# A change to a kernel

A Trainium2 kernel in raw Bass for eight cores. Each change is traced through the code before it is run; then its result is given, and at the end why.

## The inputs

From the reference program:

~~~python
kernel_name = 'mk_prb_d1_jaxref_2048_a8fe0f'
def setup_inputs(seed: int = 0):
    np.random.seed(seed)
    _w = jnp.asarray
    def _L0_attn_setup():
        import jax, jax.numpy as jnp
        import numpy as np
        D_MODEL = 2048
        N_HEADS = 16
        D_K = D_MODEL // N_HEADS
        EPS = 1e-06
        key = jax.random.key(seed)
        ks = jax.random.split(key, 9)
        s = 1.0 / np.sqrt(D_MODEL)
        return {'x': jax.random.normal(ks[0], (4, 4096, D_MODEL), dtype=jnp.float32), 'Wq': jax.random.normal(ks[1], (D_MODEL, D_MODEL), dtype=jnp.float32) * s, 'bq': jnp.zeros((D_MODEL,), dtype=jnp.float32), 'Wk': jax.random.normal(ks[2], (D_MODEL, D_MODEL), dtype=jnp.float32) * s, 'bk': jnp.zeros((D_MODEL,), dtype=jnp.float32), 'Wv': jax.random.normal(ks[3], (D_MODEL, D_MODEL), dtype=jnp.float32) * s, 'bv': jnp.zeros((D_MODEL,), dtype=jnp.float32), 'Wo': jax.random.normal(ks[4], (D_MODEL, D_MODEL), dtype=jnp.float32) * s, 'bo': jnp.zeros((D_MODEL,), dtype=jnp.float32)}
    _L0_attn_in = _L0_attn_setup()
    def _L0_ffn_setup():
        import jax, jax.numpy as jnp
        import numpy as np
        HIDDEN = 2048
        INTER = 5504
        LUT_SIZE = 16
        def _ghost_linear(x, idx, lut):
            w = lut[idx]
            return jnp.einsum('bsh,oh->bso', x, w)
        key = jax.random.key(seed)
        k_x, k_lut, k_g, k_u, k_d = jax.random.split(key, 5)
        x = jax.random.normal(k_x, (2, 4096, HIDDEN), dtype=jnp.float32)
        lut = jax.random.normal(k_lut, (LUT_SIZE,), dtype=jnp.float32) * 0.02
        gate_idx = jax.random.randint(k_g, (INTER, HIDDEN), 0, LUT_SIZE, dtype=jnp.int32)
        up_idx = jax.random.randint(k_u, (INTER, HIDDEN), 0, LUT_SIZE, dtype=jnp.int32)
        down_idx = jax.random.randint(k_d, (HIDDEN, INTER), 0, LUT_SIZE, dtype=jnp.int32)
        return {'x': x, 'lut': lut, 'gate_idx': gate_idx, 'up_idx': up_idx, 'down_idx': down_idx}
    _L0_ffn_in = _L0_ffn_setup()
    _d = {
        "L0_attn_x": _L0_attn_in["x"],
        "L0_attn_Wq": _L0_attn_in["Wq"],
        "L0_attn_bq": _L0_attn_in["bq"],
        "L0_attn_Wk": _L0_attn_in["Wk"],
        "L0_attn_bk": _L0_attn_in["bk"],
        "L0_attn_Wv": _L0_attn_in["Wv"],
        "L0_attn_bv": _L0_attn_in["bv"],
        "L0_attn_Wo": _L0_attn_in["Wo"],
        "L0_attn_bo": _L0_attn_in["bo"],
        "L0_ffn_lut": _L0_ffn_in["lut"],
        "L0_ffn_gate_idx": _L0_ffn_in["gate_idx"],
        "L0_ffn_up_idx": _L0_ffn_in["up_idx"],
        "L0_ffn_down_idx": _L0_ffn_in["down_idx"],
    }
    _x0 = _d["L0_attn_x"]
    _d["L0_attn_x"] = jax.random.normal(jax.random.fold_in(jax.random.key(seed), 1), (2, 4096, 2048), dtype=_x0.dtype)
    del _x0
    return _d
~~~

## The kernel

This version passes the check below. Parts that the changes do not touch are left out, as marked.

~~~python
import contextlib
import numpy as np
import ml_dtypes
import concourse.bass as bass
import concourse.mybir as mybir
from concourse.bass_utils import run_bass_kernel_spmd
F32 = mybir.dt.float32
BF16 = mybir.dt.bfloat16
I8 = mybir.dt.int8
I32 = mybir.dt.int32
U16 = mybir.dt.uint16
U8 = mybir.dt.uint8
AF = mybir.ActivationFunctionType
ALU = mybir.AluOpType
D = 2048
H = 16
S = 4096
T = 1024
NT = 32
OT = 8
DC = 16
IC = 43
NG = 2 * IC
NK = 3 * IC
NU = 4 * NT
# ... lines 26 to 31 stand in the diff
    if u < 32:
        return u % 8, u // 8
    return 8 + (u - 32) // 4, (u - 32) % 4
def first_unit(t):
    return t if t < OT else 32 + 4 * (t - OT)
# ... lines 37 to 49 left out
    return PL0[k] + (m + 2, m + 1, m + 1 if m < VEC2 else m)[vec_pairs(k)]
VEC2 = 2
PL0 = [0]
for _k in range(NK):
# ... lines 54 to 66 stand in the diff
KS = 0
while PL0[KS + 2] <= PL_Q[-1]:
    KS += 2
PL_G = [PL_Q[-1] + 6 * (ic + 1) + (ic + 1) // 8 for ic in range(IC)]
# ... lines 71 to 76 left out
KA = tile_at(PL_A[NU - 7]) + 2
# ... lines 78 to 83 left out
def build():
    nc = bass.Bass("TRN2", target_bir_lowering=False, dynamic_dma_scratch_size=4096)
    xb = nc.dram_tensor("xb", [S, D], F32, kind="ExternalInput").ap()
    wk = nc.dram_tensor("wk", [4, 128, DC * 512], F32, kind="ExternalInput").ap()
    wv = nc.dram_tensor("wv", [4, 128, DC * 512], F32, kind="ExternalInput").ap()
    wq = nc.dram_tensor("wq", [4, 128, DC * 512], F32, kind="ExternalInput").ap()
# ... lines 90 to 95 left out
    lut16 = nc.dram_tensor("lut16", [1, 16], F32, kind="ExternalInput").ap()
    dkc = nc.dram_tensor("dkc", [128, NT], F32, kind="ExternalInput").ap()
    epc = nc.dram_tensor("epc", [128, OT], F32, kind="ExternalInput").ap()
    eye_in = nc.dram_tensor("eye_in", [128, 128], BF16, kind="ExternalInput").ap()
# ... lines 100 to 102 left out
    with es:
        def sb(stack, name, shape, dt):
            return stack.enter_context(nc.sbuf_tensor(name, shape, dt))
        def ps(name, shape, dt):
            return es.enter_context(nc.psum_tensor(name, shape, dt))
        def sem(name):
            return es.enter_context(nc.semaphore(name))
        eye_sb = sb(es, "eye_sb", [128, 128], BF16)
        ones_r = sb(es, "ones_r", [1, 128], BF16)
        lut_s = sb(es, "lut_s", [1, 16], F32)
        lut_b = sb(es, "lut_b", [1, 16], BF16)
        lutw = sb(es, "lutw", [128, 16], BF16)
# ... lines 115 to 120 left out
        dk_sb = sb(es, "dk_sb", [128, NT], F32)
        bq_sb = sb(es, "bq_sb", [128, H], F32)
        st6 = sb(es, "st6", [128, 4, 6], F32)
        mv = sb(es, "mv", [128, 2], F32)
        rstd = sb(es, "rstd", [128, 2], F32)
# ... lines 126 to 129 left out
        epc_sb = sb(es, "epc_sb", [128, OT], F32)
# ... lines 131 to 137 left out
        xown = sb(esO, "xown", [128, DC, T], BF16)
# ... lines 139 to 145 left out
        wk_bf = sb(esA, "wk_bf", [128, 4, DC, 512], BF16)
        wv_bf = sb(esA, "wv_bf", [128, 4, DC, 512], BF16)
        xt0 = sb(esA, "xt0", [128, D], F32)
        xn0 = sb(esA, "xn0", [128, D], BF16)
        xmid = [sb(esA, f"xmid{i}", [128, DC, 128], BF16) for i in range(2)]
        kbuf = [sb(esA, f"kbuf{i}", [128, 512], BF16) for i in range(2)]
        vbuf = [sb(esA, f"vbuf{i}", [128, 4, 129], BF16) for i in range(2)]
# ... lines 153 to 159 stand in the diff
        xn12 = [sb(esS, f"xn{i}", [128, D], BF16) for i in (1, 2)]
        esS.close()
        xts = [xt0] + xt12 + [xt3]
        xns = [xn0] + xn12
        esQ = contextlib.ExitStack()
        wq_bf = sb(esQ, "wq_bf", [128, 4, DC, 512], BF16)
# ... lines 166 to 190 left out
        kvb = [ps(f"kvb{i}", [128, 512], F32) for i in range(5)]
        pp = [ps(f"pp{i}", [128, 512], F32) for i in range(2)]
        with nc.psum_tensor("ps_t", [128, 8, 128], BF16) as ps_t:
            pass
        ps_o = ps("ps_o", [128, 512], F32)
        bank = kvb + pp
# ... lines 197 to 203 stand in the diff
        s_eye = sem("s_eye")
        s_dk = sem("s_dk")
        s_bq = sem("s_bq")
        s_bk0 = sem("s_bk0")
        s_bk = sem("s_bk")
        s_bv = sem("s_bv")
        s_ep = sem("s_ep")
        s_cst = sem("s_cst")
        s_lb = sem("s_lb")
# ... lines 213 to 218 stand in the diff
        s_wv = [sem(f"s_wv{i}") for i in range(4)]
        s_wq = [sem(f"s_wq{i}") for i in range(4)]
# ... lines 221 to 226 stand in the diff
        s_xb = sem("s_xb")
        s_xe = sem("s_xe")
        s_k = sem("s_k")
        s_v = sem("s_v")
        s_kv = sem("s_kv")
        s_ke = sem("s_ke")
        s_ve = sem("s_ve")
# ... lines 234 to 259 left out
        def x_slot(t):
            return t % 4 if t < OT else 0
        def x_round(t):
            return t // 4 + 1 if t < OT else 3 + (t - OT)
        def xn_slot(t):
            return t % 3 if t < OT else 0
        def xT(t, dc):
            if t < OT:
                return xown[:, dc, t * 128 : (t + 1) * 128]
            return xmid[t % 2][:, dc, :]
        def xT_half(t, g):
            return xown[:, g * 8 : (g + 1) * 8, t * 128 : (t + 1) * 128]
        def dec_idx(eng, k):
            if k >= 2:
                eng.wait_ge(s_pl, PL0[k - 1])
                if vec_pairs(k - 2):
                    eng.wait_ge(s_mn, 7 * (k - 2) + (1, 1, VEC2 + 1)[vec_pairs(k - 2)])
            eng.dma_start(out=gi[k % 2][:], in_=gidx[k, :, :]).then_inc((s_gis if gi_sync(k) else s_gi)[k % 2], 16)
        def dec_out(eng, k):
            eng.wait_ge(s_mn, 7 * (k + 1))
            eng.dma_start(out=wh[k, :, :], in_=wdec[k % 2][:].bitcast(BF16)).then_inc((s_whs if k < KS else s_wh)[k % 2], 16)
        def wh_done(eng, k):
            if k < KS:
                eng.wait_ge(s_whs[k % 2], 16 * (k // 2 + 1))
            else:
                eng.wait_ge(s_wh[k % 2], 16 * ((k - KS) // 2 + 1))
        rsc = []
        act_at = [0, 0]
        def dec_act(scalar, upto):
            while PL0[act_at[0]] + act_at[1] < min(upto, PL_ALL):
                k, i = act_at
                if i == 0:
                    scalar.wait_ge(s_e, k + 1)
                if i == 0 and vec_pairs(k) == 0:
                    if k >= 2:
                        wh_done(scalar, k - 2)
                    out = wdec[k % 2]
                else:
                    n = ring_no(k, i)
                    if n >= NS:
                        scalar.wait_ge(s_mn, n - NS + 1)
                    out = pln[n % NS]
                p = i if vec_pairs(k) else (i + 7) % 8
                scalar.activation(out[:], gi[k % 2][:].bitcast(BF16), AF.Abs, bias=bi8[:, p : p + 1],
                                  scale=rsc[p]).then_inc(s_pl, 1)
                act_at[1] += 1
                if act_at[1] == act_planes(k):
                    act_at[0], act_at[1] = k + 1, 0
        def dec_code(vector, k):
            w32 = gi[k % 2][:].bitcast(I32)
            vector.wait_ge((s_gis if gi_sync(k) else s_gi)[k % 2], 16 * gi_count(k))
            vector.tensor_scalar(w32, w32, 0x0E010E01, 0x30003000, ALU.bitwise_and,
                                 ALU.bitwise_or).then_inc(s_e, 1)
        def dec_pair(vector, k, i, w):
            vector.drain()
            vector.tensor_scalar(w[:].bitcast(I32), gi[k % 2][:].bitcast(I32), swi[:, i : i + 1], None,
                                 ALU.bitwise_xor)
            vector.drain()
            vector.tensor_scalar(w[:], w[:], hi[:, i : i + 1], lo[:, i : i + 1], ALU.mult, ALU.max)
        dve_at = [0]
        def dec_dve(vector, upto):
            while dve_at[0] < 7 * NK:
                k, m = divmod(dve_at[0], 7)
                need = min_needs(k, m)
                if need > upto:
                    return
                if m == 4 and k + 1 < NK:
                    dec_code(vector, k + 1)
                if m == 6 and k + 1 < NK and vec_pairs(k + 1):
                    if k >= 1:
                        wh_done(vector, k - 1)
                    dec_pair(vector, k + 1, 7, wdec[(k + 1) % 2])
                if m == VEC2 and vec_pairs(k) == 2:
                    dec_pair(vector, k, 6, pln[(7 * k + m) % NS])
                else:
                    vector.wait_ge(s_pl, need)
                if m > 0 or vec_pairs(k):
                    vector.drain()
                vector.tensor_tensor(wdec[k % 2][:], wdec[k % 2][:], pln[(7 * k + m) % NS][:],
                                     ALU.min).then_inc(s_mn, 1)
                dve_at[0] += 1
        def ln_root(scalar, t):
            scalar.wait_ge(s_var, t + 1)
# ... lines 343 to 350 stand in the diff
            vector.drain().then_inc(s_var, 1)
# ... lines 352 to 387 stand in the diff
                    dc = g * 8 + c
                    i = tensor.transpose((ps_u if g else ps_t)[:, c, :],
                                         xn[:, dc * 128 : (dc + 1) * 128], eye_sb[:])
                i.then_inc(s_t, 1)
        def ln_norm(vector, t):
            x_t, xn = xts[x_slot(t)], xns[xn_slot(t)]
            vector.wait_ge(s_sq, t + 1)
            vector.reciprocal(rstd[:, 0:1], sdev[:])
            vector.drain()
            if t > OT:
                vector.wait_ge(s_xe, 16 * (t - OT))
            for g in range(2):
                vector.tensor_scalar(xn[:, g * 1024 : (g + 1) * 1024],
                                     x_t[:, g * 1024 : (g + 1) * 1024],
# ... lines 402 to 423 stand in the diff
            if t == 0 and j > 0:
# ... lines 425 to 479 stand in the diff
                lhs = kb[:, h4 * 128 : (h4 + 1) * 128]
                if h < 15:
                    i = tensor.matmul(kvb[h // 3][:, (h % 3) * 129 : (h % 3) * 129 + 129], lhs,
                                      vb[:, h4, :], start=st, stop=sp, skip_group_check=True)
                else:
                    tensor.matmul(kvb[0][:, 387:512], lhs, vb[:, h4, 0:125],
                                  start=st, stop=sp, skip_group_check=True)
                    i = tensor.matmul(kvb[1][:, 387:391], lhs, vb[:, h4, 125:129],
                                      start=st, stop=sp, skip_group_check=True)
            i.then_inc(s_kv, 1)
        def kv_evict(vector, h):
            vector.scalar_tensor_tensor(
                KV_sb[:, h, 0:128], bv_sb[:, h * 128 : (h + 1) * 128], ksum[:, h : h + 1],
                kvb[h // 3][:, (h % 3) * 129 : (h % 3) * 129 + 128], ALU.mult, ALU.add)
        def kv_evict_last(vector):
            vector.scalar_tensor_tensor(KV_sb[:, 15, 0:125], bv_sb[:, 1920:2045], ksum[:, 15:16],
                                        kvb[0][:, 387:512], ALU.mult, ALU.add)
            vector.scalar_tensor_tensor(KV_sb[:, 15, 125:128], bv_sb[:, 2045:2048], ksum[:, 15:16],
                                        kvb[1][:, 387:390], ALU.mult, ALU.add)
# ... lines 499 to 508 left out
        def o_norm(vector, t, g):
# ... lines 510 to 514 left out
            vector.tensor_scalar(zz[:, 0:n], po[:, :, 128], epc_sb[:, t : t + 1], None, ALU.add)
            vector.drain()
            vector.reciprocal(zz[:, 0:n], zz[:, 0:n])
            vector.drain()
            if g == 0 and t > 0:
                vector.wait_ge(s_oT, 16 * t)
            vector.tensor_tensor(aO[:, h0 * 128 : (h0 + n) * 128].rearrange("p (a b) -> p a b", a=n),
                                 po[:, :, 0:128], zz[:, 0:n].unsqueeze(2).to_broadcast([128, n, 128]),
                                 ALU.mult).then_inc(s_oe, 1)
# ... lines 524 to 528 left out
        def w3_wait(eng, n):
            q, ic = divmod(4 * n + 3, IC)
            if ic < IC - 8:
                eng.wait_ge(s_ch, NEV * q + ic + 3)
            else:
                eng.wait_ge(s_d, 8 * (q + 1))
# ... lines 535 to 562 stand in the diff
                        xT_dma(sync, p)
                        if p + 1 < NT:
# ... lines 565 to 571 stand in the diff
                            dec_idx(sync, kd + 2)
                        dec_out(sync, kd)
                        kd += 1
                while kd < KS:
                    dec_idx(sync, kd + 2)
                    dec_out(sync, kd)
                    if kd == KF:
# ... lines 579 to 582 left out
                    kd += 1
                for k in range(3, NG):
# ... lines 585 to 591 left out
                    if k >= 13 and k % 8 == 5 and (k - 13) // 8 < OT:
                        oT_dma(sync, (k - 13) // 8)
                n3 = 0
                for q in range(4):
# ... lines 596 to 598 left out
                    for t in range(8):
                        if q > 0:
                            sync.wait_ge(s_y[t], 16 * q)
                        sync.dma_start(out=xo[t][:],
                                       in_=xb[t * 128 : (t + 1) * 128,
# ... lines 604 to 620 left out
            def _(gpsimd):
                gpsimd.memset(ones_r[:], 1.0)
                gpsimd.memset(lneps[:], LN_EPS)
# ... lines 624 to 629 stand in the diff
                gpsimd.dma_start(out=bk_bf[:, 0:512], in_=bk[:, 0:512]).then_inc(s_bk0, 16)
                for c in range(4):
                    gpsimd.dma_start(out=wv_bf[:, 0, 4 * c : 4 * c + 4, :],
# ... lines 633 to 648 stand in the diff
                kd = KW
                for u in range(8, NU):
                    if u >= 124:
                        j = u - 124
                        gpsimd.wait_ge(s_k, u + 1)
# ... lines 654 to 656 left out
                    while kd < KS and PL0[kd + 1] <= PL_A[u]:
                        if not gi_sync(kd + 2):
                            dec_idx(gpsimd, kd + 2)
                        kd += 1
                for k in range(KS, NK):
                    if k + 2 < NK:
                        dec_idx(gpsimd, k + 2)
# ... lines 664 to 666 left out
                    if 0 <= c < 4:
                        gpsimd.wait_ge(s_oT, 16 * OT)
                        gpsimd.dma_start(out=wos[c // 2][:, c % 2 * 4 : c % 2 * 4 + 4, :],
                                         in_=wo[0, :, c * 2048 : (c + 1) * 2048]).then_inc(s_wos[c // 2], 16)
                    for q in range(4):
# ... lines 672 to 680 left out
                        if PRE_K[q] <= k < PRE_K[q] + 4:
                            for t in (2 * (k - PRE_K[q]), 2 * (k - PRE_K[q]) + 1):
                                gpsimd.wait_ge(s_xo[t], 16 * (q + 1))
                                gpsimd.dma_start(out=xo[t][:], in_=bo[:, q * 512 : (q + 1) * 512],
                                                 accum_op=ALU.add).then_inc(s_pre[t], 16)
            @blk.scalar
            def _(scalar):
                for p in range(8):
                    rsc.append(scalar.alloc_register(f"rsc{p}"))
# ... lines 690 to 739 stand in the diff
                        dec_act(scalar, PL_G[ic] - (4, 2)[h2])
                        scalar.wait_ge(s_g, 2 * ic + h2 + 1)
                        if ic > 0:
                            scalar.wait_ge(s_h, 2 * ic + h2 - 1)
                        scalar.activation(silu[h2][:], bank[(4 * ic + h2) % 6][:],
                                          AF.Silu).then_inc(s_si, 1)
                    dec_act(scalar, PL_G[ic])
# ... lines 747 to 754 stand in the diff
                vector.tensor_scalar(patm[:], patf[:], 2048.0, None, ALU.is_lt)
                vector.drain()
                vector.scalar_tensor_tensor(patd[:], patf[:], 32768.0, patm[:], ALU.subtract, ALU.mult)
                vector.drain()
                vector.tensor_tensor(patf[:], patf[:], patd[:], ALU.subtract)
                vector.drain()
                pr = patf[:].rearrange("p (a b) -> p a b", b=2)
                vector.tensor_tensor(sc8[:], pr[:, :, 0], pr[:, :, 1], ALU.add)
                vector.drain()
                vector.wait_ge(s_cst, 1)
                vector.scalar_tensor_tensor(bi8[:], sc8[:], -128.0, pr[:, :, 0], ALU.mult, ALU.subtract)
                vector.drain()
                vector.tensor_tensor(sc8[:], sc8[:], ebase[:], ALU.mult)
# ... lines 768 to 770 left out
                vector.drain()
                vector.tensor_copy(swi[:], swf[:])
                vector.drain()
                vector.scalar_tensor_tensor(swt[:], swi[:], 16, swi[:], ALU.logical_shift_left, ALU.bitwise_or)
                vector.drain()
                for i in (6, 7):
# ... lines 777 to 825 stand in the diff
                    h, h2 = divmod(g, 2)
                    vector.wait_ge(s_q, g + 1)
                    vector.tensor_scalar(QT[:, h, h2 * 512 : (h2 + 1) * 512], qbank[g % 3][:],
                                         bq_sb[:, h : h + 1], 0.0, ALU.add, ALU.max).then_inc(s_qe, 1)
                    if g == 0:
                        vector.wait_ge(s_kv, NU)
                        for b in range(5):
                            vector.tensor_copy(
                                ksum[:, 3 * b : 3 * b + 3],
                                kvb[b][:, 0:387].rearrange("p (a b) -> p a b", a=3)[:, :, 128])
                        vector.tensor_copy(ksum[:, 15:16], kvb[1][:, 390:391])
                        vector.drain()
                        vector.wait_ge(s_bv, 16)
                    elif g < 16:
                        kv_evict(vector, g - 1)
                    elif g == 16:
                        kv_evict_last(vector)
                        vector.drain().then_inc(s_kvs, 1)
                    dec_dve(vector, PL_Q[g])
                for ic in range(IC):
                    t, s = divmod(ic - 2, 4)
                    for h2 in range(2):
                        dec_dve(vector, PL_G[ic] - (3, 1)[h2])
                        vector.wait_ge(s_si, 2 * ic + h2 + 1)
                        vector.wait_ge(s_u, 2 * ic + h2 + 1)
                        vector.tensor_tensor(hT[:, ic, h2 * 512 : (h2 + 1) * 512], silu[h2][:],
                                             bank[(4 * ic + 2 + h2) % 6][:], ALU.mult).then_inc(s_h, 1)
                        if 0 <= t < OT and s < 3:
                            o_norm(vector, t, 2 * s + h2)
                for q in range(4):
                    dec_dve(vector, PL_D[q] if q < 3 else PL_ALL)
                    for t in range(8):
                        vector.wait_ge(s_d, 8 * q + t + 1)
                        vector.wait_ge(s_pre[t], 16 * (q + 1))
                        vector.tensor_tensor(xo[t][:], dbank[t][:], xo[t][:], ALU.add).then_inc(s_ye, 1)
                        if t % 2:
                            dec_dve(vector, min(PL_D[q] + t, PL_ALL))
            @blk.tensor
# ... lines 864 to 885 stand in the diff
                for h in range(H):
                    j, c0 = h // 4, (h % 4) * 128
                    if h % 4 == 0:
                        tensor.wait_ge(s_wq[j], 64)
                    for h2 in range(2):
                        g = 2 * h + h2
                        if g == 1:
                            tensor.wait_ge(s_ke, NU)
                        elif g == 2:
                            tensor.wait_ge(s_ve, NU)
                        elif g >= 3:
                            tensor.wait_ge(s_qe, g - 2)
                        for dc in range(DC):
                            i = tensor.matmul(qbank[g % 3][:], wq_bf[:, j, dc, c0 : c0 + 128],
                                              xown[:, dc, h2 * 512 : (h2 + 1) * 512],
                                              start=(dc == 0), stop=(dc == DC - 1))
                        i.then_inc(s_q, 1)
                        if g == 0:
                            kv_mm(tensor, NU - 1)
                tensor.wait_ge(s_kvs, 1)
                for ic in range(IC):
                    for m in range(2):
                        k = 2 * ic + m
                        tensor.wait_ge(s_wr[k % 3], 16 * (k // 3 + 1))
                        for h2 in range(2):
# ... lines 911 to 916 left out
                            for dc in range(DC):
                                i = tensor.matmul(bank[g % 6][:], wring[k % 3][:, dc * 128 : (dc + 1) * 128],
                                                  xown[:, dc, h2 * 512 : (h2 + 1) * 512],
                                                  start=(dc == 0), stop=(dc == DC - 1))
                            i.then_inc(s_u if m else s_g, 1)
                            t, s = divmod(ic - 2, 4)
                            if m == 1 and 0 <= t < OT and s < 3:
                                o_mm(tensor, t, 2 * s + h2)
                w3_seen = [-1]
                for q in range(4):
# ... lines 927 to 948 left out
                    for t in range(8):
                        if q == 0:
                            if t == 0:
                                tensor.wait_ge(s_oT, 16 * OT)
# ... lines 953 to 1023 left out
~~~

## The check

Each version is built for the chip and then run in the instruction-level simulator with its race detector on. The run must end, and the outputs must be finite and agree with the reference within bounds. A version can fail by a data race, a semaphore race, a deadlock, NaN or inf, wrong values, a read of memory that it has not written, or a refusal by the build. The simulator fills memory that was never written with NaN and refuses most reads of bytes that still belong to an earlier tile.

## Change 1, to the kernel above

~~~diff
--- before.py
+++ after.py
@@ -26,6 +26,7 @@
 NS = 3
 WCH = 16
 NW3 = 6
+NVF = 6
 LN_EPS = 1e-5
 Z_EPS = 1e-6
 def unit(u):
@@ -54,13 +55,12 @@
     PL0.append(PL0[-1] + act_planes(_k))
 PL_ALL = PL0[NK]
 def planes_by_unit():
-    out, n = [], PL_PRO
+    out, n = [], 2
     for u in range(NU):
-        if u >= 4:
-            n += 1 if u < 7 else (4 if u % 5 == 0 else 3)
+        if u >= 5:
+            n += 2 if u < 7 else (4 if u % 5 == 0 else 3)
         out.append(n)
     return out
-PL_PRO = 8
 KW = 8
 PL_A = planes_by_unit()
 PL_Q = [PL_A[-1] + 13 * (g + 1) // 8 for g in range(2 * H)]
@@ -153,7 +153,10 @@
         bk_bf = sb(esA, "bk_bf", [128, D], BF16)
         esA.close()
         esS = contextlib.ExitStack()
-        sb(esS, "pad_s0", [128, 3, DC, 512], BF16)
+        sb(esS, "pad_s0", [128, 2, DC, 512], BF16)
+        kfirst = sb(esS, "kfirst", [128, 8, 512], BF16)
+        vfirst = sb(esS, "vfirst", [128, NVF, 4, 129], BF16)
+        sb(esS, "pad_s2", [128, 992], BF16)
         xt12 = [sb(esS, f"xt{i}", [128, D], F32) for i in (1, 2)]
         sb(esS, "pad_s1", [128, 3, DC, 512], BF16)
         xt3 = sb(esS, "xt3", [128, D], F32)
@@ -197,7 +200,8 @@
         qbank = [ps_o, pp[0], pp[1]]
         kvbank = [ps_o, pp[0], pp[1]]
         obank = [pp[1], ps_o]
-        kbank = [pp[0], kvb[2], kvb[3]]
+        kfirst_bank = [kvb[2], kvb[3], pp[0], pp[1], kvb[0], kvb[2], pp[0], kvb[2]]
+        vfirst_bank = [kvb[2], kvb[3], pp[0], pp[1], kvb[1], kvb[3], pp[1], kvb[3]]
         ps_u = kvb[4][:].bitcast(BF16).rearrange("p (a b) -> p a b", a=8)
         dbank = [kvb[4], pp[0], pp[1], ps_o, kvb[0], kvb[1], kvb[2], kvb[3]]
         s_lut = sem("s_lut")
@@ -213,6 +217,7 @@
         s_lp = sem("s_lp")
         s_sc8 = sem("s_sc8")
         s_x = [sem(f"s_x{i}") for i in range(4)]
+        s_xl = [sem(f"s_xl{i}") for i in range(4)]
         s_wk0 = [sem(f"s_wk0{i}") for i in range(4)]
         s_wv0 = [sem(f"s_wv0{i}") for i in range(4)]
         s_wk = [sem(f"s_wk{i}") for i in range(4)]
@@ -221,6 +226,8 @@
         s_var = sem("s_var")
         s_sq = sem("s_sq")
         s_xn = sem("s_xn")
+        s_n0 = sem("s_n0")
+        s_n1 = sem("s_n1")
         s_t = sem("s_t")
         s_rs = sem("s_rs")
         s_xa = sem("s_xa")
@@ -343,8 +350,13 @@
             scalar.activation(sdev[:], mv[:, 1:2], AF.Sqrt, bias=lneps[:, 0:1]).then_inc(s_sq, 1)
         def ln_stats(vector, t):
             x_t = xts[x_slot(t)]
-            vector.wait_ge(s_x[x_slot(t)], 16 * x_round(t))
+            if t < 4:
+                vector.wait_ge(s_xl[t], 16)
+            else:
+                vector.wait_ge(s_x[x_slot(t)], 16 * x_round(t))
             for c in range(4):
+                if t < 4 and c == 2:
+                    vector.wait_ge(s_x[t], 16)
                 vector.bn_stats(st6[:, c, :], x_t[:, c * 512 : (c + 1) * 512])
             vector.drain()
             vector.bn_aggr(mv[:], st6[:])
@@ -352,36 +364,38 @@
         def ln_scale(vector, t):
             vector.wait_ge(s_sq, t + 1)
             if t >= 2:
-                vector.wait_ge(s_xn, 2 * (t - 1))
+                vector.wait_ge(s_n1, t - 1)
             r = rstd[:, t % 2 : t % 2 + 1]
             vector.reciprocal(r, sdev[:])
             vector.drain()
             vector.scalar_tensor_tensor(nbias[:, t % 2 : t % 2 + 1], mv[:, 0:1], -1.0, r,
                                         ALU.mult, ALU.mult).then_inc(s_rs, 1)
+        def ln_norm_lead(vector, t):
+            x_t, xn = xts[x_slot(t)], xns[xn_slot(t)]
+            if t >= 3:
+                vector.wait_ge(s_t, 2 * (t - 2))
+            vector.tensor_scalar(xn[:, 0:1024], x_t[:, 0:1024], mv[:, 0:1], rstd[:, t % 2 : t % 2 + 1],
+                                 ALU.subtract, ALU.mult).then_inc(s_n0, 1)
         def ln_norm_act(scalar, t):
             x_t, xn = xts[x_slot(t)], xns[xn_slot(t)]
             scalar.wait_ge(s_rs, t + 1)
             if t >= 3:
                 scalar.wait_ge(s_t, 2 * (t - 2))
-            for g in range(2):
+            for g in range(1 if t < 4 else 0, 2):
                 scalar.activation(xn[:, g * 1024 : (g + 1) * 1024],
                                   x_t[:, g * 1024 : (g + 1) * 1024], AF.Identity,
                                   bias=nbias[:, t % 2 : t % 2 + 1],
-                                  scale=rstd[:, t % 2 : t % 2 + 1]).then_inc(s_xn, 1)
+                                  scale=rstd[:, t % 2 : t % 2 + 1]).then_inc(s_n1 if g else s_n0, 1)
         def own_evict_a(scalar, t):
             scalar.wait_ge(s_t, 2 * t + 1)
             scalar.copy(xT_half(t, 0), ps_t[:]).then_inc(s_xa, 1)
-        def own_evict_b(eng, t):
-            eng.wait_ge(s_t, 2 * t + 2)
-            if t < 2:
-                i = eng.copy(xT_half(t, 1), ps_u)
-            else:
-                i = eng.tensor_copy(xT_half(t, 1), ps_u)
-            i.then_inc(s_xb, 1)
+        def own_evict_b(vector, t):
+            vector.wait_ge(s_t, 2 * t + 2)
+            vector.tensor_copy(xT_half(t, 1), ps_u).then_inc(s_xb, 1)
         def own_pe(tensor, t):
             xn = xns[xn_slot(t)]
             for g in range(2):
-                tensor.wait_ge(s_xn, 2 * t + g + 1)
+                tensor.wait_ge(s_n1 if g else s_n0, t + 1)
                 if t:
                     tensor.wait_ge(s_xb if g else s_xa, t)
                 for c in range(8):
@@ -402,22 +416,52 @@
                                      mv[:, 0:1], rstd[:, 0:1],
                                      ALU.subtract, ALU.mult).then_inc(s_xn, 1)
         def xT_dma(sync, p):
-            sync.wait_ge(s_xn, 2 * p + 2)
+            sync.wait_ge(s_xn, 2 * (p - OT) + 2)
             if p >= OT + 2:
                 sync.wait_ge(s_v, first_unit(p - 1))
             sync.dma_start_transpose(xmid[p % 2][:], xns[xn_slot(p)][:]).then_inc(s_xe, 16)
         def k_bank(u):
-            return kbank[u % 3] if u < 8 else kvbank[2 * (u - 8) % 3]
+            return kfirst_bank[u] if u < 8 else kvbank[2 * (u - 8) % 3]
         def v_bank(u):
-            return pp[1] if u < 8 else kvbank[(2 * (u - 8) + 1) % 3]
-        def k_mm(tensor, u, nxt=None):
+            return vfirst_bank[u] if u < 8 else kvbank[(2 * (u - 8) + 1) % 3]
+        def k_buf(u):
+            return kfirst[:, u, :] if u < 8 else kbuf[u % 2][:]
+        def v_buf(u):
+            return vfirst[:, u % NVF, :, :] if u < 8 else vbuf[u % 2][:]
+        def k_first(tensor, u, c):
+            if c == 0:
+                if u == 4:
+                    tensor.wait_ge(s_sc8, 1)
+                elif u in (5, 6):
+                    tensor.wait_ge(s_ve, (1, 3)[u - 5])
+                elif u == 7:
+                    tensor.wait_ge(s_ke, 6)
+                tensor.wait_ge(s_xa, u + 1)
+            elif c == 2:
+                tensor.wait_ge(s_xb, u + 1)
+            if u == 0:
+                tensor.wait_ge(s_wk0[c], 16)
+            for dc in range(4 * c, 4 * c + 4):
+                i = tensor.matmul(k_bank(u)[:], xT(u, dc), wk_bf[:, 0, dc, :],
+                                  start=(dc == 0), stop=(dc == DC - 1))
+            if c == 3:
+                i.then_inc(s_k, 1)
+        def v_first(tensor, u, c):
+            if c == 0:
+                if u < 4:
+                    tensor.wait_ge(s_ke, u + 1)
+                elif u > 4:
+                    tensor.wait_ge(s_ve, (2, 4, 6)[u - 5])
+            if u == 0:
+                tensor.wait_ge(s_wv0[c], 16)
+            for dc in range(4 * c, 4 * c + 4):
+                i = tensor.matmul(v_bank(u)[:], xT(u, dc), wv_bf[:, 0, dc, :],
+                                  start=(dc == 0), stop=(dc == DC - 1))
+            if c == 3:
+                i.then_inc(s_v, 1)
+        def k_mm(tensor, u):
             t, j = unit(u)
-            if u < 8:
-                tensor.wait_ge(s_xa, t + 1)
-                tensor.wait_ge(s_xb, t + 1)
-                if u >= 3:
-                    tensor.wait_ge(s_ke, u - 2)
-            elif u > 8:
+            if u > 8:
                 tensor.wait_ge(s_ve, u - 1)
             if t >= OT and j == 0:
                 tensor.wait_ge(s_xe, 16 * (t - OT + 1))
@@ -425,55 +469,47 @@
                 tensor.wait_ge(s_wk[j], 64)
             kb = k_bank(u)
             for dc in range(DC):
-                if nxt is not None and dc == 8:
-                    own_pe(tensor, nxt)
-                if u == 0 and dc % 4 == 0:
-                    tensor.wait_ge(s_wk0[dc // 4], 16)
                 i = tensor.matmul(kb[:], xT(t, dc), wk_bf[:, j, dc, :],
                                   start=(dc == 0), stop=(dc == DC - 1))
             i.then_inc(s_k, 1)
-        def v_mm(tensor, u, nxt=None):
+        def v_mm(tensor, u):
             t, j = unit(u)
             if t == 0 and j > 0:
                 tensor.wait_ge(s_wv[j], 64)
-            if 0 < u < 8:
-                tensor.wait_ge(s_ve, u)
-            elif u >= 8:
-                tensor.wait_ge(s_ke, u)
+            tensor.wait_ge(s_ke, u)
             vp = v_bank(u)
             for dc in range(DC):
-                if u == 0 and dc % 4 == 0:
-                    tensor.wait_ge(s_wv0[dc // 4], 16)
-                if nxt is not None and dc == 4:
-                    own_pe(tensor, nxt)
                 i = tensor.matmul(vp[:], xT(t, dc), wv_bf[:, j, dc, :],
                                   start=(dc == 0), stop=(dc == DC - 1))
             i.then_inc(s_v, 1)
+        def buf_free(eng, u):
+            if u >= 8:
+                eng.wait_ge(s_kv, u - 1)
+            elif u >= NVF:
+                eng.wait_ge(s_kv, u - NVF + 1)
         def k_evict(vector, u):
             t, j = unit(u)
-            kb = k_bank(u)
+            kd, vd = k_buf(u), v_buf(u)
             vector.wait_ge(s_k, u + 1)
-            if u >= 2:
-                vector.wait_ge(s_kv, u - 1)
-            vector.tensor_tensor(kbuf[u % 2][:], kb[:], bk_bf[:, j * 512 : (j + 1) * 512], ALU.add)
+            buf_free(vector, u)
+            vector.tensor_tensor(kd, k_bank(u)[:], bk_bf[:, j * 512 : (j + 1) * 512], ALU.add)
             if u < 32 or j < 2:
-                vector.tensor_copy(vbuf[u % 2][:, :, 128], dk_sb[:, t : t + 1].to_broadcast([128, 4]))
+                vector.tensor_copy(vd[:, :, 128], dk_sb[:, t : t + 1].to_broadcast([128, 4]))
             vector.drain()
-            vector.tensor_scalar(kbuf[u % 2][:], kbuf[u % 2][:], 0.0, None, ALU.max).then_inc(s_ke, 1)
+            vector.tensor_scalar(kd, kd, 0.0, None, ALU.max).then_inc(s_ke, 1)
         def v_evict(scalar, u):
             scalar.wait_ge(s_v, u + 1)
-            if u >= 2:
-                scalar.wait_ge(s_kv, u - 1)
+            buf_free(scalar, u)
             if u == 0:
                 scalar.wait_ge(s_dk, 16)
             t = unit(u)[0]
-            scalar.activation(vbuf[u % 2][:, :, 0:128], v_bank(u)[:].rearrange("p (a b) -> p a b", a=4),
+            scalar.activation(v_buf(u)[:, :, 0:128], v_bank(u)[:].rearrange("p (a b) -> p a b", a=4),
                               AF.Copy, scale=dk_sb[:, t : t + 1]).then_inc(s_ve, 1)
         def kv_mm(tensor, u):
             t, j = unit(u)
-            kb, vb = kbuf[u % 2], vbuf[u % 2]
+            kb, vb = k_buf(u), v_buf(u)
             tensor.wait_ge(s_ke, u + 1)
-            tensor.wait_ge(s_ve, u + 1)
+            tensor.wait_ge(s_ve, max(u + 1, 5))
             for h4 in range(4):
                 h = 4 * j + h4
                 st, sp = t == 0 and h in (0, 3, 6, 9, 12), t == NT - 1
@@ -535,28 +571,31 @@
         with nc.Block() as blk:
             @blk.sync
             def _(sync):
-                sync.dma_start(out=lut_s[:], in_=lut16).then_inc(s_lut, 16)
-                sync.dma_start(out=xts[0][:], in_=xb[0:128, :]).then_inc(s_x[0], 16)
-                sync.dma_start(out=eye_sb[:], in_=eye_in).then_inc(s_eye, 16)
-                sync.dma_start(out=dk_sb[:], in_=dkc).then_inc(s_dk, 16)
-                sync.dma_start(out=xts[1][:], in_=xb[128:256, :]).then_inc(s_x[1], 16)
-                dec_idx(sync, 0)
-                for t in (2, 3):
-                    sync.dma_start(out=xts[t][:], in_=xb[t * 128 : (t + 1) * 128, :]).then_inc(s_x[t], 16)
-                sync.wait_ge(s_wv0[2], 16)
+                for t in range(4):
+                    sync.dma_start(out=xts[t][:, 0:1024],
+                                   in_=xb[t * 128 : (t + 1) * 128, 0:1024]).then_inc(s_xl[t], 16)
+                    sync.dma_start(out=xts[t][:, 1024:2048],
+                                   in_=xb[t * 128 : (t + 1) * 128, 1024:2048]).then_inc(s_x[t], 16)
+                    if t == 0:
+                        sync.dma_start(out=lut_s[:], in_=lut16).then_inc(s_lut, 16)
+                        sync.dma_start(out=eye_sb[:], in_=eye_in).then_inc(s_eye, 16)
+                    elif t == 2:
+                        sync.dma_start(out=dk_sb[:], in_=dkc).then_inc(s_dk, 16)
+                sync.wait_ge(s_wv0[0], 16)
                 for t in range(4, OT):
-                    sync.wait_ge(s_xn, 2 * (t - 3))
+                    sync.wait_ge(s_n0, t - 3)
+                    sync.wait_ge(s_n1, t - 3)
                     sync.dma_start(out=xts[t % 4][:],
                                    in_=xb[t * 128 : (t + 1) * 128, :]).then_inc(s_x[t % 4], 16)
-                    if t == 4:
-                        dec_idx(sync, 1)
+                    if t in (4, 6):
+                        dec_idx(sync, (t - 4) // 2)
                 kd = 0
                 for u in range(4, NU):
                     p, r = OT + (u - 28) // 4, (u - 28) % 4
                     if u == 12:
                         sync.dma_start(out=bq_sb[:], in_=bq).then_inc(s_bq, 16)
                         sync.dma_start(out=epc_sb[:], in_=epc).then_inc(s_ep, 16)
-                        sync.wait_ge(s_xn, 10)
+                        sync.wait_ge(s_n1, 5)
                         sync.dma_start(out=xts[0][:],
                                        in_=xb[OT * 128 : (OT + 1) * 128, :]).then_inc(s_x[0], 16)
                     if u >= 28 and r == 1 and p < NT:
@@ -565,7 +604,7 @@
                             sync.dma_start(out=xts[0][:],
                                            in_=xb[(p + 1) * 128 : (p + 2) * 128, :]).then_inc(s_x[0], 16)
                     if u == 123:
-                        sync.wait_ge(s_xn, 2 * NT)
+                        sync.wait_ge(s_xn, 2 * (NT - OT))
                         sync.dma_start(out=bv_sb[:], in_=bv).then_inc(s_bv, 16)
                     while PL0[kd + 1] <= PL_A[u]:
                         if gi_sync(kd + 2):
@@ -624,6 +663,7 @@
                 for i in range(8):
                     gpsimd.memset(ebase[:, i : i + 1], float(2.0 ** (38 - 4 * i)))
                 gpsimd.drain().then_inc(s_cst, 1)
+                gpsimd.wait_ge(s_x[0], 16)
                 for c in range(4):
                     gpsimd.dma_start(out=wk_bf[:, 0, 4 * c : 4 * c + 4, :],
                                      in_=wk[0, :, c * 2048 : (c + 1) * 2048]).then_inc(s_wk0[c], 16)
@@ -633,16 +673,14 @@
                                      in_=wv[0, :, c * 2048 : (c + 1) * 2048]).then_inc(s_wv0[c], 16)
                 for j in range(1, 4):
                     if j == 1:
-                        gpsimd.wait_ge(s_x[0], 32)
-                    elif j == 3:
-                        gpsimd.wait_ge(s_xn, 2 * OT)
+                        gpsimd.wait_ge(s_x[1], 32)
+                    elif j == 2:
+                        gpsimd.wait_ge(s_kv, 8)
                     for c in range(4):
                         gpsimd.dma_start(out=wk_bf[:, j, 4 * c : 4 * c + 4, :],
                                          in_=wk[j, :, c * 2048 : (c + 1) * 2048]).then_inc(s_wk[j], 16)
                     if j == 1:
                         gpsimd.dma_start(out=bk_bf[:, 512:2048], in_=bk[:, 512:2048]).then_inc(s_bk, 16)
-                    elif j == 3:
-                        gpsimd.wait_ge(s_t, 2 * OT)
                     for c in range(4):
                         gpsimd.dma_start(out=wv_bf[:, j, 4 * c : 4 * c + 4, :],
                                          in_=wv[j, :, c * 2048 : (c + 1) * 2048]).then_inc(s_wv[j], 16)
@@ -690,50 +728,31 @@
                 scalar.wait_ge(s_lut, 16)
                 scalar.copy(lut_b[:], lut_s[:]).then_inc(s_lb, 1)
                 scalar.wait_ge(s_cst, 1)
-                ln_root(scalar, 0)
-                ln_norm_act(scalar, 0)
-                own_evict_a(scalar, 0)
-                own_evict_b(scalar, 0)
-                ln_root(scalar, 1)
-                ln_norm_act(scalar, 1)
-                own_evict_a(scalar, 1)
-                own_evict_b(scalar, 1)
+                for t in range(4):
+                    ln_root(scalar, t)
+                    ln_norm_act(scalar, t)
+                    own_evict_a(scalar, t)
                 scalar.wait_ge(s_sc8, 1)
                 for p in range(8):
                     scalar.reg_load(rsc[p], sc8[0:1, p : p + 1].bitcast(I32))
+                ln_root(scalar, 4)
+                ln_norm_act(scalar, 4)
+                own_evict_a(scalar, 4)
                 dec_act(scalar, 2)
-                ln_root(scalar, 2)
-                ln_norm_act(scalar, 2)
-                ln_root(scalar, 3)
-                own_evict_a(scalar, 2)
-                ln_norm_act(scalar, 3)
-                dec_act(scalar, 3)
-                own_evict_a(scalar, 3)
-                dec_act(scalar, 5)
-                v_evict(scalar, 0)
-                dec_act(scalar, 6)
-                ln_root(scalar, 4)
-                v_evict(scalar, 1)
-                ln_norm_act(scalar, 4)
-                v_evict(scalar, 2)
-                dec_act(scalar, 7)
-                ln_root(scalar, 5)
-                own_evict_a(scalar, 4)
-                ln_norm_act(scalar, 5)
-                v_evict(scalar, 3)
-                dec_act(scalar, PL_PRO)
-                own_evict_a(scalar, 5)
-                for u in range(4, NU):
-                    if u in (4, 5):
-                        ln_root(scalar, u + 2)
-                        ln_norm_act(scalar, u + 2)
+                for u in range(5):
+                    v_evict(scalar, u)
+                for t in range(5, OT):
+                    ln_root(scalar, t)
+                    ln_norm_act(scalar, t)
+                    own_evict_a(scalar, t)
+                    dec_act(scalar, PL_A[t])
+                    v_evict(scalar, t)
+                for u in range(8, NU):
                     if u > 28 and u % 4 == 1 and u < NU - 4:
                         dec_act(scalar, PL_A[u - 1] + 1)
                         ln_root(scalar, OT + (u - 28) // 4)
                     dec_act(scalar, PL_A[u])
                     v_evict(scalar, u)
-                    if u in (4, 5):
-                        own_evict_a(scalar, u + 2)
                 dec_act(scalar, PL_Q[-1])
                 for ic in range(IC):
                     for h2 in range(2):
@@ -747,8 +766,11 @@
                 dec_act(scalar, PL_ALL)
             @blk.vector
             def _(vector):
+                ln_stats(vector, 0)
+                ln_scale(vector, 0)
+                ln_norm_lead(vector, 0)
                 vector.wait_ge(s_lp, 1)
-                vector.tensor_copy(lutw[:], pp[0][:, 0:16])
+                vector.tensor_copy(lutw[:], kvb[0][:, 0:16])
                 vector.drain()
                 vector.tensor_copy(patf[:], lutw[:].bitcast(U16))
                 vector.drain()
@@ -777,49 +799,39 @@
                     vector.tensor_scalar(swi[:, i : i + 1], swt[:, i : i + 1],
                                          0x30003000 + i * 0x02000200, None, ALU.bitwise_or)
                 vector.drain().then_inc(s_sc8, 1)
-                for t in range(2):
+                own_evict_b(vector, 0)
+                for t in range(1, 4):
                     ln_stats(vector, t)
                     ln_scale(vector, t)
+                    ln_norm_lead(vector, t)
+                    own_evict_b(vector, t)
+                vector.wait_ge(s_bk0, 16)
+                vector.wait_ge(s_dk, 16)
+                for u in range(4):
+                    k_evict(vector, u)
+                ln_stats(vector, 4)
+                ln_scale(vector, 4)
+                own_evict_b(vector, 4)
                 dec_code(vector, 0)
-                for t in (2, 3):
+                k_evict(vector, 4)
+                dec_dve(vector, 2)
+                for t in range(5, OT):
                     ln_stats(vector, t)
                     ln_scale(vector, t)
-                    if t == 2:
-                        dec_dve(vector, 2)
-                vector.wait_ge(s_bk0, 16)
-                vector.wait_ge(s_dk, 16)
-                k_evict(vector, 0)
-                own_evict_b(vector, 2)
-                vector.drain()
-                k_evict(vector, 1)
-                own_evict_b(vector, 3)
-                dec_dve(vector, 5)
-                ln_stats(vector, 4)
-                ln_scale(vector, 4)
-                k_evict(vector, 2)
-                ln_stats(vector, 5)
-                ln_scale(vector, 5)
-                k_evict(vector, 3)
-                own_evict_b(vector, 4)
-                dec_dve(vector, PL_PRO)
-                own_evict_b(vector, 5)
-                for u in range(4, NU):
+                    own_evict_b(vector, t)
+                    k_evict(vector, t)
+                    dec_dve(vector, PL_A[t])
+                for u in range(8, NU):
                     if u == 8:
                         vector.wait_ge(s_bk, 16)
                     p, r = OT + (u - 28) // 4, (u - 28) % 4
-                    if u in (4, 5):
-                        ln_stats(vector, u + 2)
-                        ln_scale(vector, u + 2)
                     k_evict(vector, u)
-                    if u in (4, 5):
-                        own_evict_b(vector, u + 2)
-                    else:
-                        dec_dve(vector, PL_A[u - 1] + 1)
-                        if u >= 28 and p < NT:
-                            if r == 0:
-                                ln_stats(vector, p)
-                            elif r == 1:
-                                ln_norm(vector, p)
+                    dec_dve(vector, PL_A[u - 1] + 1)
+                    if u >= 28 and p < NT:
+                        if r == 0:
+                            ln_stats(vector, p)
+                        elif r == 1:
+                            ln_norm(vector, p)
                     dec_dve(vector, PL_A[u])
                 vector.wait_ge(s_bq, 16)
                 for g in range(2 * H):
@@ -864,22 +876,53 @@
             def _(tensor):
                 tensor.wait_ge(s_lb, 1)
                 tensor.wait_ge(s_cst, 1)
-                tensor.matmul(pp[0][:, 0:16], ones_r[:], lut_b[:], start=True, stop=True).then_inc(s_lp, 1)
+                tensor.matmul(kvb[0][:, 0:16], ones_r[:], lut_b[:], start=True, stop=True).then_inc(s_lp, 1)
                 tensor.wait_ge(s_eye, 16)
                 own_pe(tensor, 0)
-                tensor.wait_ge(s_sc8, 1)
-                for t in range(3):
-                    k_mm(tensor, t, t + 1)
-                k_mm(tensor, 3)
-                v_mm(tensor, 0)
-                v_mm(tensor, 1)
-                kv_mm(tensor, 0)
-                v_mm(tensor, 2)
-                kv_mm(tensor, 1)
-                v_mm(tensor, 3, 4)
-                kv_mm(tensor, 2)
-                for u in range(4, NU):
-                    k_mm(tensor, u, u + 1 if u < 7 else None)
+                k_first(tensor, 0, 0)
+                own_pe(tensor, 1)
+                k_first(tensor, 1, 0)
+                k_first(tensor, 0, 1)
+                k_first(tensor, 1, 1)
+                own_pe(tensor, 2)
+                for c in range(2):
+                    k_first(tensor, 2, c)
+                for u in range(3):
+                    k_first(tensor, u, 2)
+                own_pe(tensor, 3)
+                for u in range(3):
+                    k_first(tensor, u, 3)
+                for c in range(4):
+                    k_first(tensor, 3, c)
+                for u in range(4):
+                    v_first(tensor, u, 0)
+                for u in range(4):
+                    if u == 3:
+                        own_pe(tensor, 4)
+                    v_first(tensor, u, 1)
+                for c in range(4):
+                    k_first(tensor, 4, c)
+                for c in range(2):
+                    v_first(tensor, 4, c)
+                for u in range(5):
+                    v_first(tensor, u, 2)
+                for u in range(5):
+                    if u == 3:
+                        own_pe(tensor, 5)
+                    v_first(tensor, u, 3)
+                for t in range(5, OT):
+                    for c in range(4):
+                        k_first(tensor, t, c)
+                    if t < OT - 1:
+                        own_pe(tensor, t + 1)
+                    for u in ((0, 1), (3, 4), (5,))[t - 5]:
+                        kv_mm(tensor, u)
+                    for c in range(4):
+                        v_first(tensor, t, c)
+                    for u in ((2,), (), (6,))[t - 5]:
+                        kv_mm(tensor, u)
+                for u in range(8, NU):
+                    k_mm(tensor, u)
                     v_mm(tensor, u)
                     kv_mm(tensor, u - 1)
                 tensor.wait_ge(s_ve, NU - 1)
~~~

### Trace

1. Hunks in order.
- `NVF = 6` is added. `planes_by_unit` starts at 2, and `PL_PRO` goes.
- One slice of `pad_s0` becomes `kfirst`, `vfirst` and `pad_s2`.
- `kfirst_bank` and `vfirst_bank` replace `kbank`.
- New semaphores are `s_xl`, `s_n0` and `s_n1`. `s_xn` now counts only tiles from OT on.
- `ln_stats` takes half-tile loads, and `ln_norm_lead` runs on Vector for t<4. `ln_norm_act` does only g=1 for t<4.
- `own_evict_b` runs on Vector only. `own_pe` waits on `s_n0`/`s_n1`.
- `k_first`/`v_first` handle units 0 to 7 in chunks. `k_buf` and `v_buf` select buffers, `buf_free` waits on `s_kv` before a buffer is reused, and `kv_mm` waits `max(u + 1, 5)` on `s_ve`.
- The sync, gpsimd, scalar, vector and tensor prologues are reordered to suit.

2. Space of the overlay. `pad_s0` was 3·16·512·2 = 49152 B. It is now 32768 + 8192 (`kfirst`) + 6·4·129·2 = 6192 (`vfirst`) + 1984 = 49136 B. With 6192 rounded up to 6208 (a multiple of 32), the total is 49152 again. `kfirst`/`vfirst` therefore lie over slice j=2 of `wk_bf`. Does the j=2 weight load overwrite them early? `gpsimd.wait_ge(s_kv, 8)` precedes it, and kv_mm(7) is the last reader. It closes.

3. Layer-norm lead on Vector. `ln_norm_lead` reads `rstd` and `mv`. `ln_scale` writes `rstd` by reciprocal, then drains. The next `bn_aggr` writes `mv` only after the drain in `ln_stats`. For t=3 the slot is xn0, and the wait `s_t >= 2` covers both halves of own_pe(0). It closes.

4. Counting on `s_n0`. The first four increments come from Vector (`ln_norm_lead` for 0 and for 1 to 3). From t=4, `range(1 if t < 4 else 0, 2)` lets Scalar do g=0 and increment `s_n0`. Can Scalar's fifth increment overtake Vector's fourth? ln_norm_act(4) waits `s_rs >= 5`, and ln_scale(4) comes after lead(3) with drains between. The order holds: the value reaches t+1 only through tile t.

5. PSUM banks early on. The lut matmul uses kvb[0], and k_first(4) takes kvb[0] after `s_sc8 >= 1`, which follows the read into `lutw`. v_first(0) reuses kvb[2] after `s_ke >= 1`. No conflict is seen up to unit 4. kv_mm(0) later writes kvb[0] and kvb[1] after `s_ve >= 5`; k_evict(4)'s read of kvb[0] would be ordered through own_pe(6) and `s_rs`.

6. Prologue progress, first part. Tensor runs own_pe(0) to own_pe(3), then k_first 0 to 3 complete (`s_k` = 4). Scalar's loop for t in range(4) supplies root, norm half and evict a. Vector supplies lead and evict b. own_pe(3) needs `s_n0 >= 4` and `s_n1 >= 4`, both available without any V result. Vector then runs k_evict(0..3), giving `s_ke` = 4, and then ln_stats(4) and ln_scale(4).

7. Does own_pe(4) get its inputs? It stands before v_first(3, 1), so `s_v` is still 0 there. It waits `s_n0 >= 5`. Scalar's ln_norm_act(4) comes after the register loads and before any v_evict, and needs `s_rs` = 5 from Vector after k_evict(3). All of that is reachable. own_evict_a(4) and own_evict_b(4) follow, so k_first(4) proceeds. dec_act(2) needs `s_e` from dec_code(0), which Vector reaches after own_evict_b(4). This part closes.

8. Does own_pe(5) get its inputs? Tensor's last V chunks are:
`for u in range(5):` / `if u == 3: own_pe(tensor, 5)` / `v_first(tensor, u, 3)`.
`v_first` increments `s_v` only when `c == 3`. Before own_pe(5), u = 0, 1 and 2 are done, so `s_v` = 3. own_pe(5) with g=0 waits `s_n0 >= 6`.

The sixth increment of `s_n0` is ln_norm_act(5), g=0, on Scalar. Scalar's order is `dec_act(scalar, 2)`, then `for u in range(5): v_evict(scalar, u)`, then `for t in range(5, OT): ln_root; ln_norm_act`. So v_evict(3), waiting `s_v >= 4`, and v_evict(4), waiting `s_v >= 5`, both come before ln_norm_act(5).

`s_v` = 4 comes from v_first(3, 3), which follows own_pe(5) on Tensor. Scalar stops at v_evict(3) with `s_v` = 3, and Tensor stops in own_pe(5) with `s_n0` = 5.

9. Can anything else break the cycle? `s_n0` is a new name, with its increments only in `ln_norm_lead` (called for t = 0 to 3) and `ln_norm_act`. `s_v` is incremented before unit 8 only by `v_first`. The Trainium skill's PSUM page says MATMULs land in issue order and the ScalarE queue is strict FIFO; a wait queued in front therefore holds back what stands behind it. Within each block the waits stand in the order written, so Scalar cannot reach ln_norm_act(5) first. The cycle holds on every schedule.

10. The same shape recurs in the later loop. At t=5 Tensor runs own_pe(6) before v_first(5). It waits `s_n0 >= 7` from ln_norm_act(6), which Scalar places after v_evict(5), waiting `s_v >= 6`. This is a second cycle with the same cause. own_pe(7) against v_evict(6) is a third.

11. Remaining places, briefly. `xT_dma` waits `2 * (p - OT) + 2`, which matches `s_xn` counting only tiles from OT on. gpsimd's wait of `s_x[1] >= 32` corresponds to tile 5's reload, which sync issues after `s_n0 >= 2` and `s_n1 >= 2`, so it is reachable. `s_wv0[0]` on sync is reached through `s_x[0] >= 16`.

12. Weighing. No certain race or build refusal was found before unit 4. The wait cycle between Tensor at own_pe(5) and Scalar at v_evict(3) is certain and comes in the prologue. The forecast is that the run stops with the engines waiting on each other.

Verdict before the run: it deadlocks (chance of passing: 3 in 100).

### Result

The version deadlocked.

~~~text
DeadlockException: Deadlock detected!
simulate(): machine quiescent with 5 timeline(s) still parked — deadlock:
  Core 0: ACT waits for PE, PE waits for ACT.
  Core 0: ACT is stuck at I-1527 (EventSemaphore, just before kernel.py:506): s_v (Sem151) is 3 and must be >= 4. PE I-9969 (Matmult, kernel.py:458) would add 1, but comes 23 instructions after I-9946, where PE is stuck; 124 more instructions would add to it.
  Core 0: PE is stuck at I-9946 (EventSemaphore, just before kernel.py:403): s_n0 (Sem143) is 5 and must be >= 6. ACT I-1535 (Activation, kernel.py:385) would add 1, but comes 8 instructions after I-1527, where ACT is stuck; 2 more instructions would add to it.
  Core 0: DVE is stuck at I-4282 (EventSemaphore, just before kernel.py:369): s_sq (Sem141) is 5 and must be >= 6. ACT I-1532 (Activation, kernel.py:350) would add 1, but comes 5 instructions after I-1527, where ACT is stuck; 26 more instructions would add to it.
  Core 0: SP is stuck at I-72 (EventSemaphore, just before kernel.py:284): s_pl (Sem162) is 2 and must be >= 8. ACT I-1539 (Activation, kernel.py:310) would add 1, but comes 12 instructions after I-1527, where ACT is stuck; 888 more instructions would add to it.
  Core 0: PL is stuck at I-892 (EventSemaphore, just before kernel.py:680): s_kv (Sem152) is 0 and must be >= 8. PE I-10018 (Matmult, kernel.py:518) would add 1, but comes 72 instructions after I-9946, where PE is stuck; 127 more instructions would add to it.
~~~

## Trying a fix

Step 8 found this cycle: ACT is parked in `v_evict(3)` with `s_v` at 3 of 4, PE in `own_pe(5)` with `s_n0` at 5 of 6. Step 10 names the repeats. `ln_norm_act` for tiles 5 to 7 must precede the evictions that block it.

~~~diff
--- before.py
+++ after.py
@@ -740,12 +740,13 @@
                 own_evict_a(scalar, 4)
                 dec_act(scalar, 2)
-                for u in range(5):
+                for u in range(OT):
+                    if u >= 5:
+                        dec_act(scalar, PL_A[u])
+                    if u in (3, 5, 6):
+                        t = max(u + 1, 5)
+                        ln_root(scalar, t)
+                        ln_norm_act(scalar, t)
+                        own_evict_a(scalar, t)
                     v_evict(scalar, u)
-                for t in range(5, OT):
-                    ln_root(scalar, t)
-                    ln_norm_act(scalar, t)
-                    own_evict_a(scalar, t)
-                    dec_act(scalar, PL_A[t])
-                    v_evict(scalar, t)
                 for u in range(8, NU):
                     if u > 28 and u % 4 == 1 and u < NU - 4:
~~~

Tile 5 is normalised before `v_evict(3)`, tiles 6 and 7 before `v_evict(5)` and `v_evict(6)`, matching Tensor's order. `dec_act(PL_A[u])` stays ahead of the next tile, because Vector's `dec_dve(PL_A[u])` precedes its `ln_stats`. Counts on `s_ve`, `s_n0` and `s_xa` are unchanged, and `kv_mm(0)` still follows `k_evict(4)` through `s_rs`. The remaining risk is a race that the deadlock hid, in the overlay or in left-out lines. Chance of passing: 83 in 100.

The patched version passed the check.

The pass confirms that Scalar's reordering alone clears all three cycles of steps 8 and 10; Vector and Tensor needed no edit, and the patched version was not run on a chip. The patch cures the fault and keeps all three of Tensor's interleavings. In exchange, v_evict(3) and v_evict(4) now queue behind Scalar's work on tile 5, v_evict(5) behind its work on tile 6, and v_evict(6) behind its work on tile 7.

## Why change 1 failed

The deciding rule comes from the code: each block runs in program order, so the instruction that gives a wait its last needed count may not stand behind a wait on the waiter's own later work, whether directly or through other engines.

Before the change, Scalar normalised two tiles ahead. ln_norm_act(5) stood before v_evict(3), and `ln_norm_act(scalar, u + 2)` before v_evict(u) for units 4 and 5.

A chip would hang too (not run), since these are the program's own semaphore waits. The Trainium skill's page on debugging hangs names unsatisfiable waits as a cause.

The trace in hindsight. The forecast was right, and step 8 decided it; steps 8 to 10 hold.

The second and third cycles of step 10 are real in the printed code, but the first run stopped before it could reach them. The patched version has neither, because ln_norm_act(6) precedes v_evict(5) and ln_norm_act(7) precedes v_evict(6).

The overlay in step 2 rests on an allocation whose neighbouring lines are partly left out, and the deadlocked run did not reach the reuse of that space. Nor did it reach kv_mm(0), whose ordering step 5 argues. The patched version ran through both, and the check reported nothing.

To carry over. When a prologue is reordered on several engines, walk the queues together: for every wait, check that the instruction giving the last needed increment does not stand behind a wait on the waiter's own later work, directly or through a chain of other engines, counting increments that fire only on the last chunk.
